# A change to a kernel

A Trainium2 kernel in raw Bass. Each change is traced through the code before it is run; then its result is given, and at the end why.

## The inputs

From the reference program:

~~~python
kernel_name = 'mk_dlrm_tower_d1_rec_r8_325c94'
~~~

The reference program's inputs, by name, type and shape:

~~~text
dense_ctx: float32 [2048, 16]
ids: int32 [2048, 40]
tbl_0: float32 [12500, 64]
tbl_1: float32 [1250, 64]
tbl_2: float32 [1250, 64]
tbl_3: float32 [125000, 64]
tbl_4: float32 [1250, 64]
tbl_5: float32 [12500, 64]
tbl_6: float32 [125000, 64]
tbl_7: float32 [1000, 64]
tbl_8: float32 [1000, 64]
tbl_9: float32 [125000, 64]
tbl_10: float32 [12500, 64]
tbl_11: float32 [1250, 64]
tbl_12: float32 [12500, 64]
tbl_13: float32 [1250, 64]
tbl_14: float32 [1000, 64]
tbl_15: float32 [1250, 64]
tbl_16: float32 [1250, 64]
tbl_17: float32 [1250, 64]
tbl_18: float32 [1250, 64]
tbl_19: float32 [1250, 64]
tbl_20: float32 [1000, 64]
tbl_21: float32 [1000, 64]
tbl_22: float32 [1250, 64]
tbl_23: float32 [1000, 64]
tbl_24: float32 [1250, 64]
tbl_25: float32 [12500, 64]
tbl_26: float32 [12500, 64]
tbl_27: float32 [1250, 64]
tbl_28: float32 [1250, 64]
tbl_29: float32 [12500, 64]
tbl_30: float32 [1250, 64]
tbl_31: float32 [1000, 64]
tbl_32: float32 [1000, 64]
tbl_33: float32 [1000, 64]
tbl_34: float32 [1000, 64]
tbl_35: float32 [1250, 64]
tbl_36: float32 [1250, 64]
tbl_37: float32 [1000, 64]
tbl_38: float32 [1000, 64]
tbl_39: float32 [1250, 64]
W_top1: float32 [796, 512]
b_top1: float32 [512]
W_top2: float32 [512, 256]
b_top2: float32 [256]
W_top3: float32 [256, 1]
L0_rec_W: float32 [780, 64, 64]
~~~

## The kernel

This version passes the check below.

~~~python
import concourse.bass as bass
import concourse.mybir as mybir
import numpy as np
from contextlib import ExitStack
B, F, D, DENSE = 2048, 40, 64, 16
N1, N2 = 512, 256
P128 = 128
SIZES = (512, 512, 512, 512)
GROUPS = len(SIZES)
GB = max(SIZES)
FIRST_ROW = [sum(SIZES[:_g]) for _g in range(GROUPS)]
TILES = [_s // P128 for _s in SIZES]
PAIRS = F // 2
JP = 4
J0 = PAIRS - JP
CROWD = 11
B_ROWS = 16
B_PAIRS = 2 * B_ROWS * 2 * JP
def row_items(k):
    last = J0 if k < B_ROWS else PAIRS
    out = [("b", k)] if k < B_ROWS else []
    out += [("a", k, jp) for jp in range(last - 1, k, -1)]
    return out + ([("d", k)] if k % 2 == 0 else [])
def group_units(g):
    a_items = [item for k in reversed(range(PAIRS)) for item in row_items(k) if item[0] != "b"]
    b_items = [("b", k, t) for k in reversed(range(B_ROWS)) for t in range(TILES[g])]
    out, i, last = [], 0, 0
    for a, item in enumerate(a_items):
        out.append(item)
        coming = a_items[a + 1][1] if a + 1 < len(a_items) else -1
        while i < len(b_items):
            k = b_items[i][1]
            if g == 0 and not (k >= item[1] or k > coming):
                break
            if a < (3 + 1.94 * i if g else last if k >= CROWD else last + 2):
                break
            out.append(b_items[i])
            i, last = i + 1, a
    return out
GROUP_UNITS = [group_units(_g) for _g in range(GROUPS)]
U0 = [sum(len(_u) for _u in GROUP_UNITS[:_g]) for _g in range(GROUPS + 1)]
UNITS = [(_g, _u) for _g in range(GROUPS) for _u in GROUP_UNITS[_g]]
TOTAL = len(UNITS)
A_AT = [_n for _n in range(TOTAL) if UNITS[_n][1][0] != "b"]
B_AT = [_n for _n in range(TOTAL) if UNITS[_n][1][0] == "b"]
A_INDEX = {_n: _a for _a, _n in enumerate(A_AT)}
B_INDEX = {_n: _b for _b, _n in enumerate(B_AT)}
A_ITEMS = [_u for _u in GROUP_UNITS[0] if _u[0] != "b"]
QUADS = len(A_ITEMS) // 2
PART = 32
PART_ENDS = (QUADS - 2 * PART, QUADS - PART, QUADS)
ZT = 2 * len(PART_ENDS) + 1
ZB_TILE = ZT - 2
H2 = ZB_TILE - 2
DENSE_ROW = 16
B0 = [sum(B_ROWS * _t for _t in TILES[:_g]) for _g in range(GROUPS + 1)]
def z_part(q):
    part = sum(q >= end for end in PART_ENDS)
    return part, q - (PART_ENDS[part - 1] if part else 0)
def z_place(block, half):
    part, at = z_part(block // 4)
    if part == 0:
        return 32 * (block % 4) + at + PART_ENDS[0] * half, 0
    return 32 * (block % 4) + at, 2 * part - 1 + half
def unit_pairs(item):
    k = item[1]
    if item[0] == "d":
        return [(0, 1, 2 * k, 2 * k + 1, False), (1, 0, 2 * k + 2, 2 * k + 3, True)]
    return [(b, h, 2 * k + b, 2 * item[2] + h, False) for b in range(2) for h in range(2)]
def on_act(i):
    if i < TILES[0] * (B_ROWS - CROWD):
        return i % 2 == 0
    return i % 6 != 5
def act_sums(i):
    return sum(on_act(x) for x in range(i))
def v_slot(g, k):
    return 2 * J0 + k - J0 if k >= J0 else g % 2 * J0 + k
U_SLOTS, P_SLOTS, PB_SLOTS, STAGE_SLOTS = 3, 8, 3, 4
LAG = 3
MLP_STEPS = N1 // P128 + N2 // P128 + 1
W_COLS, WB_COLS = 2 * D, 2 * JP * D
CHUNK, W_SLOTS = 10 * W_COLS, 3
def w_layout(g):
    at, place = 0, {}
    for unit in GROUP_UNITS[g]:
        item = unit[:2] if unit[0] == "b" else unit
        if item in place:
            continue
        cols = WB_COLS if item[0] == "b" else W_COLS
        if at % CHUNK + cols > CHUNK:
            at += CHUNK - at % CHUNK
        place[item] = at
        at += cols
    return place, -(-at // CHUNK)
W_PLACES = [w_layout(_g) for _g in range(min(GROUPS, 2))]
W_LOADS = [W_PLACES[min(_g, 1)][1] for _g in range(GROUPS)]
CHUNKS = [(_g, _x) for _g in range(GROUPS) for _x in range(W_LOADS[_g])]
W_SETS = [0, W_LOADS[0], W_LOADS[0] + W_LOADS[1]]
def w_of(n):
    g, unit = UNITS[n]
    at = W_PLACES[min(g, 1)][0][unit[:2] if unit[0] == "b" else unit]
    return sum(W_LOADS[:g]) + at // CHUNK, at % CHUNK
W_LAST = {}
for _n in range(TOTAL):
    W_LAST[w_of(_n)[0]] = _n
J_LAST = [max(_n for _n in range(TOTAL) if UNITS[_n][0] == _g and UNITS[_n][1][1] >= J0) for _g in range(GROUPS)]
FIRST_USE = {}
for _n in range(TOTAL):
    _g, _u = UNITS[_n]
    FIRST_USE.setdefault((_g, _u[1]), _n)
    if _u[0] != "b":
        FIRST_USE.setdefault((_g, _u[2] if _u[0] == "a" else _u[1] + 1), _n)
def gathers(m):
    return 2 * TILES[m // PAIRS]
def stage_index(m):
    g, r = divmod(m, PAIRS)
    return g * (PAIRS - JP) + r - JP
def ring_count(m):
    g, r = divmod(m, PAIRS)
    if r < JP:
        return sum(gathers(x * PAIRS + r) for x in range(g + 1))
    return sum(gathers(x) for x in range(m + 1)
               if x % PAIRS >= JP and (stage_index(m) - stage_index(x)) % STAGE_SLOTS == 0)
RUN_PAIRS, QUIET_PAIRS = 10, 4
MLP_APART = 10
def red_at(q):
    late = 1.9 if q % QUADS == PART_ENDS[0] else 0
    return min(A_AT[2 * q + 1] + LAG + 0.1 + late, TOTAL - 0.4 + 0.0001 * q)
def ztr_at(g):
    return B_AT[B0[g + 1] - 1] + 7.2
def mlp_at(g, m):
    at = red_at((g + 1) * QUADS - 1)
    return at + 0.01 * (m + 1) if g == GROUPS - 1 else int(at) + 8.6 + MLP_APART * m
def pair_needed(step):
    return step[1] * PAIRS + PAIRS - 1 - UNITS[step[2]][1][1]
def tr_before(m):
    before = stage_index(m) - STAGE_SLOTS
    if m % PAIRS < JP or before < 0:
        return 0
    return before // (PAIRS - JP) * PAIRS + before % (PAIRS - JP) + JP + 1
def stage_free(m, transposed):
    return transposed >= tr_before(m) and (m % PAIRS or m < 2 * PAIRS or transposed >= 0)
STEP_US = {"main": 0.885, "red": 0.885, "tr": 0.65, "ztr": 1.0}
GATHER_US, REST_US, LAND_US = 1.25, 0.6, 6.0
SPACE_US = (1.5, 1.6, 1.7, 1.8)
def step_us(step):
    if step[0] == "mlp":
        return 6.15 if step[2] < 4 else 3.6 if step[2] < 6 else 1.8
    return STEP_US[step[0]]
def schedule():
    steps = [(n, ("main", UNITS[n][0], n)) for n in range(TOTAL)]
    steps += [(red_at(q), ("red", *divmod(q, QUADS))) for q in range(GROUPS * QUADS)]
    steps += [(ztr_at(g), ("ztr", g, 0)) for g in range(GROUPS)]
    steps += [(mlp_at(g, m), ("mlp", g, m)) for g in range(GROUPS) for m in range(MLP_STEPS)]
    steps = [s for _, s in sorted(steps, key=lambda x: x[0])]
    landed, end = {}, 8.0
    for m in range(RUN_PAIRS):
        end += gathers(m) * GATHER_US + (REST_US if m >= QUIET_PAIRS else 0)
        landed[m] = end + 2.2
    out, marks, count, now, due, pair = [], [], {"main": 0, "red": 0, "mlp": 0, "ztr": 0}, 0.0, end, 0
    issued = RUN_PAIRS
    for at, step in enumerate(steps):
        if step[0] == "main":
            need = pair_needed(step)
            while pair <= need:
                while pair not in landed:
                    marks.append(None)
                    due = max(due, now) + GATHER_US + REST_US
                    if len(marks) == sum(gathers(m) for m in range(RUN_PAIRS, issued + 1)):
                        landed[issued] = due + LAND_US
                        issued += 1
                now = max(now, landed[pair]) + STEP_US["tr"] + (1.3 if pair == need else 0)
                out.append(("tr", *divmod(pair, PAIRS)))
                pair += 1
        if pair < issued and landed[pair] <= now and (pair < 2 * PAIRS or count["main"] >= U0[pair // PAIRS - 1] + 4):
            out.append(("tr", *divmod(pair, PAIRS)))
            now += STEP_US["tr"]
            pair += 1
        out.append(step)
        now += step_us(step)
        count[step[0]] += 1
        room = int(step_us(steps[at + 1]) / 1.9) if at + 1 < len(steps) else 0
        if due > now + (0.9 if room > 1 else 0):
            continue
        for extra in range(max(room, 1)):
            if issued == GROUPS * PAIRS or step[0] == "ztr" or not stage_free(issued, pair):
                break
            marks.append(None if extra else (step[0], count[step[0]]))
            if extra + 1 >= room:
                due = max(now + 1.9 * extra - 1.0, due) + SPACE_US[issued // PAIRS]
            if len(marks) == sum(gathers(m) for m in range(RUN_PAIRS, issued + 1)):
                landed[issued] = now + 1.9 * extra + LAND_US
                issued += 1
    return out, marks
PE_STEPS, GATHER_MARKS = schedule()
TR_UNIT, _units = [], 0
for _s in PE_STEPS:
    if _s[0] == "main":
        _units += 1
    elif _s[0] == "tr":
        TR_UNIT.append(_units - 0.5 + 0.0001 * len(TR_UNIT))
U_USES = [s for s in PE_STEPS if s[0] != "red"]
U_AT = {s: k for k, s in enumerate(U_USES)}
def act_order():
    steps = [(TR_UNIT[m] + 0.3, ("v", *divmod(m, PAIRS))) for m in range(GROUPS * PAIRS)]
    steps += [(red_at(g * QUADS + end - 1) + 0.00001, ("z", g, p)) for g in range(GROUPS)
              for p, end in enumerate(PART_ENDS) if p]
    steps += [(red_at(g * QUADS + PART_ENDS[0] - 1) + 0.00001, ("z0", g, 0)) for g in range(GROUPS)]
    steps += [(B_AT[i] + 1.5 + 0.2 * j, ("sum", i, j)) for i in range(len(B_AT)) if on_act(i) for j in range(4 * JP)]
    steps += [(ztr_at(g) + 0.00001, ("zb", g, 0)) for g in range(GROUPS)]
    steps += [(mlp_at(g, m) + 0.00001, ("mlp", g, m)) for g in range(GROUPS) for m in range(MLP_STEPS)]
    return [s for _, s in sorted(steps, key=lambda x: x[0])]
ACT_STEPS = act_order()
Z_STEPS = [s for s in ACT_STEPS if s[0] in ("z", "zb")]
Z_COUNT = {s: n + 1 for n, s in enumerate(Z_STEPS)}
Z0_BEFORE = {A_AT[2 * (_g * QUADS + PART_ENDS[0]) - 1] + LAG + 1: _g for _g in range(GROUPS)}
def z0_tile(g):
    return ZT if g % 2 else 0
def z_tiles(step):
    return (ZB_TILE, ZB_TILE + 1) if step[0] == "zb" else (2 * step[2] - 1, 2 * step[2])
def build(nc, ids, tables, dense_t, w_units, w1, b1, w2, b2, w3, y):
    fp32, i32 = mybir.dt.float32, mybir.dt.int32
    ALU = mybir.AluOpType
    ACT = mybir.ActivationFunctionType
    AX = mybir.AxisListType
    ctx = ExitStack()
    with ctx:
        def sb(name, shape, dt=fp32):
            return ctx.enter_context(nc.sbuf_tensor(name, shape, dt))
        def sem(name):
            return ctx.enter_context(nc.semaphore(name))
        V = sb("V", [P128, 2 * J0 + JP, GB])
        VN = sb("VN", [P128, 2, GB // P128, WB_COLS])
        wf = sb("wf", [P128, W_SLOTS, CHUNK])
        P = sb("P", [P128, P_SLOTS, 2, GB])
        PB = sb("PB", [P128, PB_SLOTS, 2, WB_COLS])
        zB = sb("zB", [P128, GB // P128, B_PAIRS])
        z = sb("z", [P128, ZT + 1, GB])
        w1s = sb("w1s", [P128, ZT, N1])
        w2s = sb("w2s", [P128, N1 // P128, N2])
        w3s = sb("w3s", [P128, N2 // P128])
        b1s = sb("b1s", [P128, N1 // P128])
        b2s = sb("b2s", [P128, N2 // P128])
        h1 = sb("h1", [P128, N1 // P128, GB])
        stage = sb("stage", [P128, STAGE_SLOTS, GB // P128, P128])
        idx = sb("idx", [P128, B // P128, F], i32)
        ident = sb("ident", [P128, P128])
        sel = sb("sel", [P128, 63])
        rest = sb("rest", [P128, 512])
        Ups = ctx.enter_context(nc.psum_tensor("Ups", [P128, U_SLOTS, 2, 512], fp32))
        Zps = ctx.enter_context(nc.psum_tensor("Zps", [P128, 2, 512], fp32))
        idx_loaded = sem("idx_loaded")
        rested = sem("rested")
        consts_loaded = sem("consts_loaded")
        ident_zeroed = sem("ident_zeroed")
        ident_ready = sem("ident_ready")
        sel_zeroed = sem("sel_zeroed")
        sel_ready = sem("sel_ready")
        gathered = [sem(f"gathered{n}") for n in range(STAGE_SLOTS)]
        natural = [sem(f"natural{n}") for n in range(JP)]
        wf_loaded = [sem(f"wf_loaded{n}") for n in range(W_SLOTS)]
        dense_loaded = sem("dense_loaded")
        tr_done = sem("tr_done")
        main_done = sem("main_done")
        red_done = sem("red_done")
        ztr_done = sem("ztr_done")
        mlp_done = sem("mlp_done")
        mul_done = sem("mul_done")
        sums_act = sem("sums_act")
        sums_dve = sem("sums_dve")
        z0_copied = sem("z0_copied")
        z0_done = sem("z0_done")
        v_done = sem("v_done")
        z_done = sem("z_done")
        mlp_out = sem("mlp_out")
        y_written = sem("y_written")
        block = ctx.enter_context(nc.Block())
        def wait(eng, s, value):
            if value > 0:
                eng.wait_ge(s, value)
        def natural_rows(m, t):
            g, r = divmod(m, PAIRS)
            if r < JP:
                at = P128 * (JP - 1 - r)
                return VN[:, g % 2, t, at:at + P128]
            return stage[:, stage_index(m) % STAGE_SLOTS, t, :]
        def landed(m):
            r = m % PAIRS
            return natural[r] if r < JP else gathered[stage_index(m) % STAGE_SLOTS]
        @block.sync
        def _(sp):
            sp.dma_start(idx[:, :, :], ids).then_inc(idx_loaded, 16)
            for c, (group, load) in enumerate(CHUNKS):
                if c == W_SLOTS:
                    for dst, src in (
                        (w1s[:, :, :], w1),
                        (w2s[:, :, :], w2.rearrange("(k p) n -> p k n", p=P128)),
                        (w3s[:, :], w3),
                        (b1s[:, :], b1),
                        (b2s[:, :], b2),
                    ):
                        sp.dma_start(dst, src).then_inc(consts_loaded, 16)
                if c >= W_SLOTS:
                    sp.wait_ge(main_done, W_LAST[c - W_SLOTS] + 1)
                for g in range(GROUPS):
                    if c == w_of(J_LAST[g])[0] + 4:
                        sp.wait_ge(z0_done, g + 1)
                        sp.dma_start(z[DENSE_ROW:DENSE_ROW + DENSE, z0_tile(g), :SIZES[g]],
                                     dense_t[:, FIRST_ROW[g]:FIRST_ROW[g] + SIZES[g]]).then_inc(dense_loaded, 16)
                x = W_SETS[min(group, 1)] + load
                sp.dma_start(wf[:, c % W_SLOTS, :], w_units[:, x * CHUNK:(x + 1) * CHUNK]
                             ).then_inc(wf_loaded[c % W_SLOTS], 16)
            sp.wait_ge(y_written, 16 * GROUPS)
        @block.gpsimd
        def _(pool):
            pool.memset(ident[:, :], 0.0).then_inc(ident_zeroed, 1)
            pool.wait_ge(ident_zeroed, 1)
            pool.affine_select(out=ident[:, :], in_=ident[:, :], compare_op=ALU.not_equal, fill=1.0, base=0,
                               pattern=[[-1, P128]], channel_multiplier=1).then_inc(ident_ready, 1)
            pool.wait_ge(idx_loaded, 16)
            pool.wait_ge(ident_ready, 1)
            marks, rests = iter(GATHER_MARKS), 0
            for m in range(GROUPS * PAIRS):
                g, r = divmod(m, PAIRS)
                if r == 0 and g > 1:
                    pool.wait_ge(mul_done, U0[g - 1])
                wait(pool, tr_done, tr_before(m))
                for t in range(TILES[g]):
                    for f in range(2):
                        mark = next(marks) if m >= RUN_PAIRS else None
                        if mark:
                            kind, count = mark
                            pool.wait_ge({"main": main_done, "red": red_done, "mlp": mlp_done}[kind], count)
                        elif m >= RUN_PAIRS or m >= QUIET_PAIRS and (t, f) == (0, 0):
                            rests += 1
                            pool.memset(rest[:, :], 0.0).then_inc(rested, 1)
                            pool.wait_ge(rested, rests)
                        field = 2 * (PAIRS - 1 - r) + f
                        pool.indirect_dma_start(
                            out=natural_rows(m, t)[:, D * f:D * f + D], out_offset=None, in_=tables[field][:, :],
                            in_offset=bass.IndirectOffsetOnAxis(
                                ap=idx[:, FIRST_ROW[g] // P128 + t, field:field + 1], axis=0),
                        ).then_inc(landed(m), 16)
        @block.scalar
        def _(act):
            for step in ACT_STEPS:
                kind, g, x = step
                if kind == "sum":
                    n = B_AT[g]
                    (group, (_, k, t)), (b, j) = UNITS[n], divmod(x, 2 * JP)
                    at = 4 * JP * (B_ROWS - 1 - k) + x
                    if x == 0:
                        act.wait_ge(mul_done, n + 1)
                        wait(act, ztr_done, group)
                    p = PB[:, g % PB_SLOTS, b, D * j:D * j + D]
                    last = act.activation(p, p, ACT.Copy, accum_out=zB[:, t, at:at + 1])
                    if x == 4 * JP - 1:
                        last.then_inc(sums_act, 1)
                    continue
                rows = SIZES[g]
                if kind == "v":
                    slot = U_AT[("tr", g, x)] % U_SLOTS
                    act.wait_ge(tr_done, g * PAIRS + x + 1)
                    if x < JP and g:
                        act.wait_ge(mul_done, J_LAST[g - 1] + 1)
                    if x >= JP and g > 1:
                        act.wait_ge(mul_done, U0[g - 1])
                    act.copy(V[:, v_slot(g, PAIRS - 1 - x), :rows], Ups[:, slot, 0, :rows]).then_inc(v_done, 1)
                elif kind == "z0":
                    act.wait_ge(red_done, g * QUADS + PART_ENDS[0])
                    if g > 1:
                        act.wait_ge(mlp_done, (g - 2) * MLP_STEPS + 4)
                    act.copy(z[:, z0_tile(g), :rows], Zps[:, 0, :rows]).then_inc(z0_copied, 1)
                elif kind == "z":
                    act.wait_ge(red_done, g * QUADS + PART_ENDS[x])
                    if g:
                        act.wait_ge(mlp_done, (g - 1) * MLP_STEPS + 4)
                    if g and 2 * x - 1 == H2:
                        act.wait_ge(y_written, 16 * g)
                    act.copy(z[:, 2 * x - 1:2 * x + 1, :rows], Zps[:, :, :rows]).then_inc(z_done, 1)
                elif kind == "zb":
                    slot = U_AT[("ztr", g, 0)] % U_SLOTS
                    act.wait_ge(ztr_done, g + 1)
                    if g:
                        act.wait_ge(mlp_done, (g - 1) * MLP_STEPS + 4)
                    act.copy(z[:, ZB_TILE:ZB_TILE + 2, :rows], Ups[:, slot, :, :rows]).then_inc(z_done, 1)
                else:
                    slot = U_AT[("mlp", g, x)] % U_SLOTS
                    out = Ups[:, slot, 0, :rows]
                    if g == 0 and x == 0:
                        act.wait_ge(consts_loaded, 16 * 5)
                    act.wait_ge(mlp_done, g * MLP_STEPS + x + 1)
                    if x < 4:
                        act.activation(h1[:, x, :rows], out, ACT.Relu, bias=b1s[:, x:x + 1]).then_inc(mlp_out, 1)
                    elif x < 6:
                        act.activation(z[:, H2 + x - 4, :rows], out, ACT.Relu, bias=b2s[:, x - 4:x - 3]
                                       ).then_inc(mlp_out, 1)
                    else:
                        act.copy(z[0:1, H2, :rows], out[0:1, :]).then_inc(mlp_out, 1)
                        act.wait_ge(mlp_out, (g + 1) * MLP_STEPS)
                        act.dma_start(y[FIRST_ROW[g]:FIRST_ROW[g] + rows, :].rearrange("n o -> o n"), z[0:1, H2, :rows]
                                      ).then_inc(y_written, 16)
        @block.vector
        def _(dve):
            dve.memset(sel[:, :], 0.0).then_inc(sel_zeroed, 1)
            dve.wait_ge(sel_zeroed, 1)
            dve.memset(sel[:, 31:32], 1.0).then_inc(sel_ready, 1)
            def row_sums(n):
                g, (_, k, t) = UNITS[n]
                i = B_INDEX[n]
                at = 4 * JP * (B_ROWS - 1 - k)
                dve.wait_ge(mul_done, n + 1)
                wait(dve, ztr_done, g)
                dve.tensor_reduce(zB[:, t, at:at + 4 * JP],
                                  PB[:, i % PB_SLOTS, :, :].rearrange("p b (j e) -> p (b j) e", e=D), AX.X, ALU.add
                                  ).then_inc(sums_dve, 1)
            owed = None
            for n in range(TOTAL):
                g, unit = UNITS[n]
                rows, slot, k = SIZES[g], U_AT[("main", g, n)] % U_SLOTS, unit[1]
                dve.wait_ge(main_done, n + 1)
                if unit[0] == "b":
                    i = B_INDEX[n] - PB_SLOTS
                    if i >= 0 and on_act(i):
                        dve.wait_ge(sums_act, act_sums(i + 1))
                    elif i >= 0:
                        dve.wait_ge(sums_dve, i + 1 - act_sums(i + 1))
                    v = VN[:, g % 2, unit[2]:unit[2] + 1, :].to_broadcast([P128, 2, WB_COLS])
                    dve.tensor_tensor(PB[:, B_INDEX[n] % PB_SLOTS, :, :], Ups[:, slot, :, :], v, ALU.mult
                                      ).then_inc(mul_done, 1)
                else:
                    if unit[0] == "d":
                        v = V[:, v_slot(g, k):v_slot(g, k) + 2, :rows]
                    else:
                        jp = v_slot(g, unit[2])
                        v = V[:, jp:jp + 1, :rows].to_broadcast([P128, 2, rows])
                    wait(dve, red_done, (A_INDEX[n] - P_SLOTS) // 2 + 1)
                    dve.tensor_tensor(P[:, A_INDEX[n] % P_SLOTS, :, :rows], Ups[:, slot, :, :rows], v, ALU.mult
                                      ).then_inc(mul_done, 1)
                if owed is not None:
                    row_sums(owed)
                owed = n if unit[0] == "b" and not on_act(B_INDEX[n]) else None
                if n in Z0_BEFORE:
                    g = Z0_BEFORE[n]
                    z0 = z[:, z0_tile(g), :SIZES[g]]
                    dve.wait_ge(z0_copied, g + 1)
                    dve.tensor_tensor(z0, Zps[:, 1, :SIZES[g]], z0, ALU.add).then_inc(z0_done, 1)
        @block.tensor
        def _(pe):
            pe.wait_ge(ident_ready, 1)
            pe.wait_ge(sel_ready, 1)
            def wait_slot(step):
                at = U_AT[step] - U_SLOTS
                if at < 0:
                    return
                kind, g, x = U_USES[at]
                if kind == "main":
                    pe.wait_ge(mul_done, x + 1)
                elif kind == "tr":
                    pe.wait_ge(v_done, g * PAIRS + x + 1)
                elif kind == "ztr":
                    pe.wait_ge(z_done, Z_COUNT[("zb", g, 0)])
                else:
                    pe.wait_ge(mlp_out, g * MLP_STEPS + x + 1)
            for step in PE_STEPS:
                kind, g, x = step
                size = SIZES[g]
                if kind != "red":
                    wait_slot(step)
                    slot = U_AT[step] % U_SLOTS
                if kind == "tr":
                    m = g * PAIRS + x
                    pe.wait_ge(landed(m), 16 * ring_count(m))
                    for t in range(TILES[g]):
                        last = pe.transpose(Ups[:, slot, 0, P128 * t:P128 * (t + 1)], natural_rows(m, t), ident[:, :])
                    last.then_inc(tr_done, 1)
                elif kind == "main":
                    unit = UNITS[x][1]
                    k = unit[1]
                    c, at = w_of(x)
                    pe.wait_ge(wf_loaded[c % W_SLOTS], 16 * (c // W_SLOTS + 1))
                    pe.wait_ge(v_done, g * PAIRS + PAIRS - k)
                    for strip in range(4):
                        out = slice(32 * strip, 32 * strip + 32)
                        for b in range(2):
                            rows = slice(D * b, D * b + D)
                            if unit[0] == "b":
                                r0 = P128 * unit[2] + 32 * strip
                                last = pe.matmul(Ups[out, slot, b, :], V[rows, v_slot(g, k), r0:r0 + 32],
                                                 wf[rows, c % W_SLOTS, at:at + WB_COLS], start=True, stop=True)
                            else:
                                field = k + 1 if unit[0] == "d" and b else k
                                last = pe.matmul(Ups[out, slot, b, :size],
                                                 wf[rows, c % W_SLOTS, at + 32 * strip:at + 32 * strip + 32],
                                                 V[rows, v_slot(g, field), :size], start=True, stop=True)
                    last.then_inc(main_done, 1)
                elif kind == "red":
                    part, at = z_part(x)
                    second = A_AT[2 * (g * QUADS + x) + 1]
                    pe.wait_ge(mul_done, second + 1)
                    if at == 0:
                        if part == 1:
                            pe.wait_ge(z0_done, g + 1)
                        else:
                            copied = ("z", g, part - 1) if part else ("z", g - 1, len(PART_ENDS) - 1)
                            wait(pe, z_done, Z_COUNT.get(copied, 0))
                    for strip in range(4):
                        a = 2 * (g * QUADS + x) + strip // 2
                        out = slice(32 * strip, 32 * strip + 32)
                        for h in range(2):
                            rows = slice(D * h, D * h + D)
                            to = at if part else at + PART_ENDS[0] * h
                            last = pe.matmul(Zps[out, h, :size], sel[rows, 31 - to:63 - to],
                                             P[rows, a % P_SLOTS, strip % 2, :size],
                                             start=at == 0, stop=x + 1 == PART_ENDS[part])
                    last.then_inc(red_done, 1)
                elif kind == "ztr":
                    pe.wait_ge(sums_act, act_sums(B0[g + 1]))
                    pe.wait_ge(sums_dve, B0[g + 1] - act_sums(B0[g + 1]))
                    for h in range(2):
                        for t in range(TILES[g]):
                            last = pe.transpose(Ups[:, slot, h, P128 * t:P128 * (t + 1)],
                                                zB[:, t, P128 * h:P128 * (h + 1)], ident[:, :])
                    last.then_inc(ztr_done, 1)
                elif x < 4:
                    if x == 0:
                        pe.wait_ge(consts_loaded, 16 * 5)
                        pe.wait_ge(dense_loaded, 16 * (g + 1))
                    ready = [s for s in Z_STEPS if s[1] == g]
                    tiles = [(None, z0_tile(g))] + [(s, k) for s in ready for k in z_tiles(s)]
                    for n, (s, k) in enumerate(tiles):
                        if x == 0 and s:
                            pe.wait_ge(z_done, Z_COUNT[s])
                        last = pe.matmul(Ups[:, slot, 0, :size], w1s[:, k % ZT, P128 * x:P128 * (x + 1)], z[:, k, :size],
                                         start=n == 0, stop=n == ZT - 1)
                    last.then_inc(mlp_done, 1)
                elif x < 6:
                    for k in range(4):
                        if x == 4:
                            pe.wait_ge(mlp_out, g * MLP_STEPS + k + 1)
                        last = pe.matmul(Ups[:, slot, 0, :size], w2s[:, k, P128 * (x - 4):P128 * (x - 3)],
                                         h1[:, k, :size], start=k == 0, stop=k == 3)
                    last.then_inc(mlp_done, 1)
                else:
                    for k in range(2):
                        pe.wait_ge(mlp_out, g * MLP_STEPS + 5 + k)
                        last = pe.matmul(Ups[0:1, slot, 0, :size], w3s[:, k:k + 1], z[:, H2 + k, :size],
                                         start=k == 0, stop=k == 1)
                    last.then_inc(mlp_done, 1)
def kernel(**inputs):
    import concourse.bacc as bacc
    from concourse.bass_utils import run_bass_kernel_spmd
    W = np.asarray(inputs["L0_rec_W"])
    W1 = np.asarray(inputs["W_top1"])
    first = {}
    for i in range(F):
        first[i] = sum(F - 1 - a for a in range(i)) - i - 1
    wu = np.zeros((2, D, W_SETS[-1] * CHUNK), W.dtype)
    w1 = np.zeros((P128, ZT, N1), W1.dtype)
    for g, (places, _) in enumerate(W_PLACES):
        for item, at in places.items():
            at += W_SETS[g] * CHUNK
            if item[0] == "b":
                for b in range(2):
                    for j in range(2 * JP):
                        wu[b, :, at + D * j:at + D * j + D] = W[first[2 * item[1] + b] + 2 * J0 + j]
            else:
                for block, half, i, j, turned in unit_pairs(item):
                    w = W[first[i] + j]
                    wu[block, :, at + D * half:at + D * half + D] = w.T if turned else w
    for n, item in enumerate(A_ITEMS):
        for block, half, i, j, _ in unit_pairs(item):
            row, tile = z_place(2 * n + block, half)
            w1[row, tile] = W1[first[i] + j]
    for k in range(B_ROWS):
        for b in range(2):
            for j in range(2 * JP):
                at = 4 * JP * (B_ROWS - 1 - k) + 2 * JP * b + j
                w1[at % P128, ZB_TILE + at // P128] = W1[first[2 * k + b] + 2 * J0 + j]
    pairs = F * (F - 1) // 2
    w1[DENSE_ROW:DENSE_ROW + DENSE, 0] = W1[pairs:]
    arrays = {
        "ids": np.ascontiguousarray(np.asarray(inputs["ids"]).reshape(B // P128, P128, F).transpose(1, 0, 2)),
        "dense_t": np.ascontiguousarray(np.asarray(inputs["dense_ctx"]).T),
        "w_units": wu.reshape(P128, W_SETS[-1] * CHUNK),
        "w1": w1,
        "b1": np.ascontiguousarray(np.asarray(inputs["b_top1"]).reshape(-1, P128).T),
        "w2": np.ascontiguousarray(inputs["W_top2"]),
        "b2": np.ascontiguousarray(np.asarray(inputs["b_top2"]).reshape(-1, P128).T),
        "w3": np.ascontiguousarray(np.asarray(inputs["W_top3"]).reshape(-1, P128).T),
    }
    for f in range(F):
        arrays[f"tbl_{f}"] = np.ascontiguousarray(inputs[f"tbl_{f}"])
    nc = bacc.Bacc("TRN2", target_bir_lowering=False, num_devices=1)
    t = {k: nc.dram_tensor(k, a.shape, mybir.dt.from_np(a.dtype), kind="ExternalInput").ap()
         for k, a in arrays.items()}
    y = nc.dram_tensor("y", [B, 1], mybir.dt.float32, kind="ExternalOutput").ap()
    build(nc, t["ids"], [t[f"tbl_{f}"] for f in range(F)], t["dense_t"], t["w_units"], t["w1"], t["b1"],
          t["w2"], t["b2"], t["w3"], y)
    r = run_bass_kernel_spmd(nc, [arrays], core_ids=[0])
    return r.results[0]["y"]
~~~

## The check

Each version is built for the chip and then run in the instruction-level simulator with its race detector on. The run must end, and the outputs must be finite and agree with the reference within bounds. A version can fail by a data race, a semaphore race, a deadlock, NaN or inf, wrong values, a read of memory that it has not written, or a refusal by the build. The simulator fills memory that was never written with NaN and refuses most reads of bytes that still belong to an earlier tile.

## Change 1, to the kernel above

~~~diff
--- before.py
+++ after.py
@@ -20,7 +20,7 @@
     last = J0 if k < B_ROWS else PAIRS
     out = [("b", k)] if k < B_ROWS else []
     out += [("a", k, jp) for jp in range(last - 1, k, -1)]
-    return out + ([("d", k)] if k % 2 == 0 else [])
+    return out + ([("d", k)] if k % 4 == 0 else [])
 def group_units(g):
     a_items = [item for k in reversed(range(PAIRS)) for item in row_items(k) if item[0] != "b"]
     b_items = [("b", k, t) for k in reversed(range(B_ROWS)) for t in range(TILES[g])]
@@ -46,7 +46,9 @@
 A_INDEX = {_n: _a for _a, _n in enumerate(A_AT)}
 B_INDEX = {_n: _b for _b, _n in enumerate(B_AT)}
 A_ITEMS = [_u for _u in GROUP_UNITS[0] if _u[0] != "b"]
-QUADS = len(A_ITEMS) // 2
+A_COUNT = len(A_ITEMS)
+QUADS = (A_COUNT + 1) // 2
+D_AT = [_n for _n in range(TOTAL) if UNITS[_n][1][0] == "d"]
 PART = 32
 PART_ENDS = (QUADS - 2 * PART, QUADS - PART, QUADS)
 ZT = 2 * len(PART_ENDS) + 1
@@ -62,11 +64,24 @@
     if part == 0:
         return 32 * (block % 4) + at + PART_ENDS[0] * half, 0
     return 32 * (block % 4) + at, 2 * part - 1 + half
+def quad_units(q):
+    g, x = divmod(q, QUADS)
+    return [A_AT[g * A_COUNT + a] for a in range(2 * x, min(2 * x + 2, A_COUNT))]
+def quads_before(a):
+    if a < P_SLOTS:
+        return 0
+    g, x = divmod(a - P_SLOTS, A_COUNT)
+    return g * QUADS + x // 2 + 1
+def strip_ends(x, strip):
+    if x == QUADS - 2 and A_COUNT % 2:
+        return strip > 1
+    return x + 1 in PART_ENDS
 def unit_pairs(item):
     k = item[1]
     if item[0] == "d":
-        return [(0, 1, 2 * k, 2 * k + 1, False), (1, 0, 2 * k + 2, 2 * k + 3, True)]
-    return [(b, h, 2 * k + b, 2 * item[2] + h, False) for b in range(2) for h in range(2)]
+        return [(0, 1, 2 * k, 2 * k + 1, False, 0), (0, 0, 2 * k + 2, 2 * k + 3, True, 1),
+                (1, 0, 2 * k + 4, 2 * k + 5, False, 0), (1, 1, 2 * k + 6, 2 * k + 7, True, 1)]
+    return [(b, h, 2 * k + b, 2 * item[2] + h, False, b) for b in range(2) for h in range(2)]
 def on_act(i):
     if i < TILES[0] * (B_ROWS - CROWD):
         return i % 2 == 0
@@ -104,12 +119,6 @@
 for _n in range(TOTAL):
     W_LAST[w_of(_n)[0]] = _n
 J_LAST = [max(_n for _n in range(TOTAL) if UNITS[_n][0] == _g and UNITS[_n][1][1] >= J0) for _g in range(GROUPS)]
-FIRST_USE = {}
-for _n in range(TOTAL):
-    _g, _u = UNITS[_n]
-    FIRST_USE.setdefault((_g, _u[1]), _n)
-    if _u[0] != "b":
-        FIRST_USE.setdefault((_g, _u[2] if _u[0] == "a" else _u[1] + 1), _n)
 def gathers(m):
     return 2 * TILES[m // PAIRS]
 def stage_index(m):
@@ -125,7 +134,7 @@
 MLP_APART = 10
 def red_at(q):
     late = 1.9 if q % QUADS == PART_ENDS[0] else 0
-    return min(A_AT[2 * q + 1] + LAG + 0.1 + late, TOTAL - 0.4 + 0.0001 * q)
+    return min(quad_units(q)[-1] + LAG + 0.1 + late, TOTAL - 0.4 + 0.0001 * q)
 def ztr_at(g):
     return B_AT[B0[g + 1] - 1] + 7.2
 def mlp_at(g, m):
@@ -133,6 +142,9 @@
     return at + 0.01 * (m + 1) if g == GROUPS - 1 else int(at) + 8.6 + MLP_APART * m
 def pair_needed(step):
     return step[1] * PAIRS + PAIRS - 1 - UNITS[step[2]][1][1]
+def mix_at(n):
+    g, (_, k) = UNITS[n]
+    return max(n - 4, TR_UNIT[g * PAIRS + PAIRS - 1 - k] + 0.31)
 def tr_before(m):
     before = stage_index(m) - STAGE_SLOTS
     if m % PAIRS < JP or before < 0:
@@ -145,7 +157,7 @@
 SPACE_US = (1.5, 1.6, 1.7, 1.8)
 def step_us(step):
     if step[0] == "mlp":
-        return 6.15 if step[2] < 4 else 3.6 if step[2] < 6 else 1.8
+        return 6.15 if step[2] < 4 else 3.6 if step[2] < 6 else 0.7
     return STEP_US[step[0]]
 def schedule():
     steps = [(n, ("main", UNITS[n][0], n)) for n in range(TOTAL)]
@@ -208,12 +220,13 @@
     steps += [(red_at(g * QUADS + PART_ENDS[0] - 1) + 0.00001, ("z0", g, 0)) for g in range(GROUPS)]
     steps += [(B_AT[i] + 1.5 + 0.2 * j, ("sum", i, j)) for i in range(len(B_AT)) if on_act(i) for j in range(4 * JP)]
     steps += [(ztr_at(g) + 0.00001, ("zb", g, 0)) for g in range(GROUPS)]
+    steps += [(mix_at(n), ("mix", UNITS[n][0], n)) for n in D_AT]
     steps += [(mlp_at(g, m) + 0.00001, ("mlp", g, m)) for g in range(GROUPS) for m in range(MLP_STEPS)]
     return [s for _, s in sorted(steps, key=lambda x: x[0])]
 ACT_STEPS = act_order()
 Z_STEPS = [s for s in ACT_STEPS if s[0] in ("z", "zb")]
 Z_COUNT = {s: n + 1 for n, s in enumerate(Z_STEPS)}
-Z0_BEFORE = {A_AT[2 * (_g * QUADS + PART_ENDS[0]) - 1] + LAG + 1: _g for _g in range(GROUPS)}
+Z0_BEFORE = {quad_units(_g * QUADS + PART_ENDS[0] - 1)[-1] + LAG + 1: _g for _g in range(GROUPS)}
 def z0_tile(g):
     return ZT if g % 2 else 0
 def z_tiles(step):
@@ -271,6 +284,7 @@
         z0_copied = sem("z0_copied")
         z0_done = sem("z0_done")
         v_done = sem("v_done")
+        mixed = sem("mixed")
         z_done = sem("z_done")
         mlp_out = sem("mlp_out")
         y_written = sem("y_written")
@@ -366,6 +380,14 @@
                     if x >= JP and g > 1:
                         act.wait_ge(mul_done, U0[g - 1])
                     act.copy(V[:, v_slot(g, PAIRS - 1 - x), :rows], Ups[:, slot, 0, :rows]).then_inc(v_done, 1)
+                elif kind == "mix":
+                    k, a = UNITS[x][1][1], A_INDEX[x]
+                    act.wait_ge(v_done, g * PAIRS + PAIRS - k)
+                    wait(act, red_done, quads_before(a))
+                    lo, hi = slice(0, D), slice(D, 2 * D)
+                    for to, b, source, at in ((hi, 0, hi, k), (lo, 0, lo, k + 1), (lo, 1, hi, k + 2), (hi, 1, lo, k + 3)):
+                        last = act.copy(P[to, a % P_SLOTS, b, :rows], V[source, v_slot(g, at), :rows])
+                    last.then_inc(mixed, 1)
                 elif kind == "z0":
                     act.wait_ge(red_done, g * QUADS + PART_ENDS[0])
                     if g > 1:
@@ -396,10 +418,10 @@
                         act.activation(z[:, H2 + x - 4, :rows], out, ACT.Relu, bias=b2s[:, x - 4:x - 3]
                                        ).then_inc(mlp_out, 1)
                     else:
-                        act.copy(z[0:1, H2, :rows], out[0:1, :]).then_inc(mlp_out, 1)
+                        act.copy(z[:, H2, :P128], out[:, :P128]).then_inc(mlp_out, 1)
                         act.wait_ge(mlp_out, (g + 1) * MLP_STEPS)
-                        act.dma_start(y[FIRST_ROW[g]:FIRST_ROW[g] + rows, :].rearrange("n o -> o n"), z[0:1, H2, :rows]
-                                      ).then_inc(y_written, 16)
+                        act.dma_start(y[FIRST_ROW[g]:FIRST_ROW[g] + rows, :].rearrange("(t n) o -> t (n o)", n=P128),
+                                      z[0:P128:32, H2, :P128]).then_inc(y_written, 16)
         @block.vector
         def _(dve):
             dve.memset(sel[:, :], 0.0).then_inc(sel_zeroed, 1)
@@ -429,14 +451,15 @@
                     dve.tensor_tensor(PB[:, B_INDEX[n] % PB_SLOTS, :, :], Ups[:, slot, :, :], v, ALU.mult
                                       ).then_inc(mul_done, 1)
                 else:
+                    p = P[:, A_INDEX[n] % P_SLOTS, :, :rows]
                     if unit[0] == "d":
-                        v = V[:, v_slot(g, k):v_slot(g, k) + 2, :rows]
+                        v = p
+                        dve.wait_ge(mixed, D_AT.index(n) + 1)
                     else:
                         jp = v_slot(g, unit[2])
                         v = V[:, jp:jp + 1, :rows].to_broadcast([P128, 2, rows])
-                    wait(dve, red_done, (A_INDEX[n] - P_SLOTS) // 2 + 1)
-                    dve.tensor_tensor(P[:, A_INDEX[n] % P_SLOTS, :, :rows], Ups[:, slot, :, :rows], v, ALU.mult
-                                      ).then_inc(mul_done, 1)
+                        wait(dve, red_done, quads_before(A_INDEX[n]))
+                    dve.tensor_tensor(p, Ups[:, slot, :, :rows], v, ALU.mult).then_inc(mul_done, 1)
                 if owed is not None:
                     row_sums(owed)
                 owed = n if unit[0] == "b" and not on_act(B_INDEX[n]) else None
@@ -489,30 +512,33 @@
                                 last = pe.matmul(Ups[out, slot, b, :], V[rows, v_slot(g, k), r0:r0 + 32],
                                                  wf[rows, c % W_SLOTS, at:at + WB_COLS], start=True, stop=True)
                             else:
-                                field = k + 1 if unit[0] == "d" and b else k
-                                last = pe.matmul(Ups[out, slot, b, :size],
+                                bank, pair = b, k
+                                if unit[0] == "d":
+                                    bank = int(b == strip // 2)
+                                    pair = k + 2 * bank + b
+                                last = pe.matmul(Ups[out, slot, bank, :size],
                                                  wf[rows, c % W_SLOTS, at + 32 * strip:at + 32 * strip + 32],
-                                                 V[rows, v_slot(g, field), :size], start=True, stop=True)
+                                                 V[rows, v_slot(g, pair), :size], start=True, stop=True)
                     last.then_inc(main_done, 1)
                 elif kind == "red":
                     part, at = z_part(x)
-                    second = A_AT[2 * (g * QUADS + x) + 1]
-                    pe.wait_ge(mul_done, second + 1)
+                    units = quad_units(g * QUADS + x)
+                    pe.wait_ge(mul_done, units[-1] + 1)
                     if at == 0:
                         if part == 1:
                             pe.wait_ge(z0_done, g + 1)
                         else:
                             copied = ("z", g, part - 1) if part else ("z", g - 1, len(PART_ENDS) - 1)
                             wait(pe, z_done, Z_COUNT.get(copied, 0))
-                    for strip in range(4):
-                        a = 2 * (g * QUADS + x) + strip // 2
+                    for strip in range(2 * len(units)):
+                        a = A_INDEX[units[strip // 2]]
                         out = slice(32 * strip, 32 * strip + 32)
                         for h in range(2):
                             rows = slice(D * h, D * h + D)
                             to = at if part else at + PART_ENDS[0] * h
                             last = pe.matmul(Zps[out, h, :size], sel[rows, 31 - to:63 - to],
                                              P[rows, a % P_SLOTS, strip % 2, :size],
-                                             start=at == 0, stop=x + 1 == PART_ENDS[part])
+                                             start=at == 0, stop=strip_ends(x, strip))
                     last.then_inc(red_done, 1)
                 elif kind == "ztr":
                     pe.wait_ge(sums_act, act_sums(B0[g + 1]))
@@ -544,8 +570,9 @@
                 else:
                     for k in range(2):
                         pe.wait_ge(mlp_out, g * MLP_STEPS + 5 + k)
-                        last = pe.matmul(Ups[0:1, slot, 0, :size], w3s[:, k:k + 1], z[:, H2 + k, :size],
-                                         start=k == 0, stop=k == 1)
+                        for t in range(TILES[g]):
+                            last = pe.matmul(Ups[32 * t:32 * t + 1, slot, 0, :P128], w3s[:, k:k + 1],
+                                             z[:, H2 + k, P128 * t:P128 * (t + 1)], start=k == 0, stop=k == 1)
                     last.then_inc(mlp_done, 1)
 def kernel(**inputs):
     import concourse.bacc as bacc
@@ -565,11 +592,11 @@
                     for j in range(2 * JP):
                         wu[b, :, at + D * j:at + D * j + D] = W[first[2 * item[1] + b] + 2 * J0 + j]
             else:
-                for block, half, i, j, turned in unit_pairs(item):
+                for _, half, i, j, turned, rows in unit_pairs(item):
                     w = W[first[i] + j]
-                    wu[block, :, at + D * half:at + D * half + D] = w.T if turned else w
+                    wu[rows, :, at + D * half:at + D * half + D] = w.T if turned else w
     for n, item in enumerate(A_ITEMS):
-        for block, half, i, j, _ in unit_pairs(item):
+        for block, half, i, j, _, _ in unit_pairs(item):
             row, tile = z_place(2 * n + block, half)
             w1[row, tile] = W1[first[i] + j]
     for k in range(B_ROWS):
~~~

### Trace

**Step 1. The hunks in order.**
- `row_items`: "d" items only at k = 0, 4, 8, 12, 16.
- `A_COUNT`, `QUADS`, `D_AT`: odd item count, quads per group rounded up.
- `quad_units`, `quads_before`, `strip_ends`: quad membership, P-slot reuse, `stop` flags.
- `unit_pairs`: a "d" covers four field pairs, with a sixth value for weight rows.
- `FIRST_USE` removed. `red_at`, `Z0_BEFORE` use `quad_units`.
- `mix_at`, `("mix", …)` and semaphore `mixed`: ScalarE copies V into P for "d" units.
- ScalarE mlp tail: copies `[:, :P128]`, then a DMA with partition step 32.
- VectorE "d": multiplies P in place, waits `mixed`.
- TensorE main "d": new bank and pair choice. Red: strips per available unit. Last mlp: four matmuls at partitions 0, 32, 64, 96.
- Host packing follows `unit_pairs`. `step_us` changes one model time.

**Step 2. Counts.** For k < 16 the "a" items number 15+14+…+0 = 120; for k ≥ 16, 3+2+1+0 = 6. With 5 "d" items, `A_COUNT` = 131, `QUADS` = 66, `PART_ENDS` = (2, 34, 66). Part 0 uses places `at + 2*half`, at most 3 in a strip, below `DENSE_ROW` = 16. Parts 1 and 2 use 0..31, so `sel[rows, 31 - to:63 - to]` stays inside 63 columns.

**Step 3. The odd last quad.** `quad_units` of x = 65 gives one unit, a = 130, so strips 0 and 1 only. Are strips 2 and 3 ended and written? `strip_ends(64, strip)` is true for strip > 1, false for 0 and 1; x = 65 gives 66 in `PART_ENDS`. Row 31 of strips 2 and 3 was written by the start matmul at x = 34 with a zero selector column, so it holds 0, and `w1` is zero there. Block 2n+block gives quad n//2 and strip 2(n%2)+block, matching `strip // 2` and `strip % 2`.

**Step 4. P slots across groups.** a = 131 is group 1, local 0. For a = 139, `quads_before` takes divmod(131, 131) = (1, 0), giving 66 + 0 + 1 = 67: exactly the quad with a = 131. For a = 137 (d16 of group 1), a-8 = 129 gives 0·66 + 64 + 1 = 65, the quad of 128 and 129. Both are the reader of the slot's former data.

**Step 5. The "d" arithmetic.** Weights: rows0 half0 = W(2k+4,2k+5), rows0 half1 = W(2k,2k+1), rows1 half0 = W(2k+2,2k+3).T, rows1 half1 = W(2k+6,2k+7).T.
- strip 0, b=0: bank 1, pair k+2, field 2k+4. P lo, bank 1 is V[hi, k+2] = 2k+5. Right.
- strip 0, b=1: bank 0, pair k+1, field 2k+3; P lo, bank 0 is V[lo, k+1] = 2k+2. Right.
- strip 2, b=0: bank 0, pair k, field 2k; P hi, bank 0 is V[hi, k] = 2k+1. Right.
- strip 2, b=1: bank 1, pair k+3, field 2k+7; P hi, bank 1 is V[lo, k+3] = 2k+6. Right.

The block/half entries name the same bank and half, so `w1` rows agree.

**Step 6. Do row tiles collide in PSUM?** Row tile 0 writes bank 1 quadrants 0, 1 and bank 0 quadrants 2, 3; row tile 1 the complement. Strip 1 b=1 (bank 0, quadrant 1) is followed by strip 2 b=0 (bank 0, quadrant 2): different row tiles, one bank, different quadrants. The Trainium skill's PSUM page quotes a warning against two row tiles in one bank at once, but its measured error is for one bank × quadrant, and it describes each bank in each partition as its own RAM. No bank × quadrant here sees both row tiles within a unit, and slot reuse waits for `mul_done`. A residual risk remains if the detector works on whole banks.

**Step 7. Ordering of the mix.** ScalarE waits `v_done` ≥ g·20 + 20 − k, and pairs arrive from 19 downward, so k..k+3 are all present. It waits `red_done` before overwriting P. Four copies, only the last increments `mixed`; ScalarE is a strict FIFO and the "sum" steps signal sixteen writes the same way. VectorE waits `D_AT.index(n) + 1`; `mix_at` is monotone in n, so counts match. The dropped `red_done` wait is carried through `mixed`. Copying partitions 64..127 to 0..63 starts at legal quadrant bases, and P and V are SBUF.

**Step 8. Can the in-order ScalarE queue block itself?** The mix for d16 of group 1: after a0, twenty "b" units follow, so d16 has local index 28 and its mix sits at 24 or so. A `v` copy of the next group's pairs 0..3 waits `mul_done` ≥ `J_LAST[g-1] + 1`, which needs that mix. Is such a `v` placed earlier? The schedule allows pair 40 from `U0[1] + 4`. It also must have landed. Gathers cost roughly 12 to 14 µs per pair, so near the start of group 1 only about 26 pairs are issued; pair 40 comes over a hundred units later. Pair 60 is equally far from the start of group 2. For pairs 20..23, d16 of group 0 is long past. This ordering holds with a wide margin, though by estimate.

**Step 9. Mix against red and z0.** A mix at n−4 waits for the quad of a−8, normally placed no later than n−3.9 on TensorE. That red needs products up to n−7, none depending on a later ScalarE step. For d12 (local 13), the quad is 2, delayed to A5+5, and it needs `z0_done`. `z0` is queued at A3+3.1, the d12 mix no earlier than A13−4 ≥ A3+6. In group 1, `Z0_BEFORE` is 24+4 = 28, d16 itself; its mix (24) precedes `z0` (27.1), and red of quad 2 is at 32. No cycle.

**Step 10. V and weights.** `J_LAST` is the "d" at k = 16, whose product follows the mix, so J-slot reuse is covered; other slots wait `U0[g-1]`. The dense load at chunk + 4 needs `z0_done`, reached with mains up to local 28 (group 0: unit 7), in chunks already loaded.

**Step 11. The last mlp step.** Four outputs of one row at partitions 32t; `start` at k = 0 clears only its own quadrant, so interleaving t within k accumulates properly. The copy reads all 128 partitions, columns 0..127: the other rows hold earlier full-partition results of that slot, so finite. It overwrites `z[:, H2]` only after `mlp_done`, hence after both k reads. Source and destination of the DMA are [4, 128], partition step in dim 0. The next z copy of tile 3 waits `y_written` ≥ 16·g.

**Step 12. Weighing.** Nothing certain was found. The riskiest new access is ScalarE's write of P beside TensorE and VectorE, closed by `wait(act, red_done, quads_before(a))` and `dve.wait_ge(mixed, …)`. Next come the row tiles sharing a bank, separated by quadrant. The forecast is a pass, with a bank conflict as the main alternative.

Verdict before the run: it passes the check (chance of passing: 82 in 100).

### Result

The version deadlocked.

~~~text
DeadlockException: Deadlock detected!
simulate(): machine quiescent with 47 timeline(s) still parked — deadlock:
  core 0 I-21080: parked on SemWait { wait: SyncWait { sync_type: semaphore, id: 131, ant_name: Some("z_done"), wait_mode: sem_ge_imm, wait_value: Some(12), wait_reg: None }, receive_overhead_ns: 29 }
  core 0 I-21143: parked on SemWait { wait: SyncWait { sync_type: semaphore, id: 133, ant_name: Some("y_written"), wait_mode: sem_ge_imm, wait_value: Some(64), wait_reg: None }, receive_overhead_ns: 0 }
  core 0 I-21153: parked on SemWait { wait: SyncWait { sync_type: semaphore, id: 97, ant_name: Some("barrier_Pool_Activation_PE_DVE_SP_release"), wait_mode: sem_ge_imm, wait_value: Some(1), wait_reg: None }, receive_overhead_ns: 11 }
[cut]
~~~

## Why change 1 failed

Another version passed the same check. Against the failing version:

~~~diff
--- before.py
+++ after.py
@@ -32,7 +32,7 @@
             k = b_items[i][1]
             if g == 0 and not (k >= item[1] or k > coming):
                 break
-            if a < (3 + 1.94 * i if g else last if k >= CROWD else last + 2):
+            if a < (3 + 1.86 * i if g else last if k >= CROWD else last + 2):
                 break
             out.append(b_items[i])
             i, last = i + 1, a
@@ -144,7 +144,8 @@
     return step[1] * PAIRS + PAIRS - 1 - UNITS[step[2]][1][1]
 def mix_at(n):
     g, (_, k) = UNITS[n]
-    return max(n - 4, TR_UNIT[g * PAIRS + PAIRS - 1 - k] + 0.31)
+    free = quads_before(A_INDEX[n])
+    return max(n - 4, TR_UNIT[g * PAIRS + PAIRS - 1 - k] + 0.31, red_at(free - 1) + 0.01 if free else 0)
 def tr_before(m):
     before = stage_index(m) - STAGE_SLOTS
     if m % PAIRS < JP or before < 0:
~~~

The last group's PE order puts `mlp` before the `ztr` it depends on. The change cuts the A items per group from 136 to 131, so a group has 195 units instead of 200, while the pacing `3 + 1.94 * i` stays.

For i = 63 the threshold is 125.22. The last "b" unit follows a = 126, at local index 127 + 63 = 190, and `ztr_at(3)` is local 197.2. `red_at` is capped at `TOTAL - 0.4 + 0.0001 * q`, about 194.63 locally, and `mlp_at(3, m)` adds only `0.01 * (m + 1)`. All seven mlp steps therefore sort before `ztr`.

At x == 0, PE runs `pe.wait_ge(z_done, Z_COUNT[s])` for ("zb", 3, 0), the twelfth z step. That copy needs `ztr_done` 4, which comes from a step later in the same PE stream. The message shows the `z_done` ≥ 12 wait, and SP waiting for `y_written` 64.

The rule comes from the code: an in-order stream cannot wait on its own later instruction. The unchanged 1.94 was safe in the passing kernel: `ztr` 197.2 against a cap near 199.6.

The 1.86 cures it: 120.18, a = 121, index 185, `ztr` at 192.2. The other hunk, in `mix_at`, moves only the mix steps on ScalarE; it changes no key of `ztr`, `zb` or `mlp`. A chip would hang too, since the code's wait is unsatisfiable; the hangs page lists such waits as a cause. No chip run is shown.

The trace in hindsight. No step placed `ztr`, `zb` and the final `mlp` steps. Step 2 found `A_COUNT` = 131 but did not carry it into `group_units`, `ztr_at` and the cap in `red_at`. Step 9 ended "No cycle" after looking only at mix, red and z0. Sorting the last group's tail gives 197.2 after 194.64.

Step 8 is also wrong: "after a0, twenty "b" units follow". For g ≥ 1 the condition `a < (3 + 1.94 * i if g` admits one "b" after a = 3 and one after a = 5, so d16 is at local 8 with its mix near 4, not 28 and 24. Step 9's `Z0_BEFORE` "24+4 = 28" should be 3 + 4 = 7, and its red of quad 2 falls near 11, not 32. Step 10 repeats the error with "mains up to local 28": for g ≥ 1, too, `z0` is added after unit 7. The mix's `red_done` wait is still only for the previous group's quad 64, so these errors give no second cycle.

To carry over. When a change alters the number of units in a hand-sorted schedule, recompute the sort keys of the last group's tail, including clamped ones and fixed pacing constants, and confirm that every producer precedes its waiter on the same engine.
